# A change to a kernel

A Trainium2 kernel in raw Bass. Each change is traced through the code before it is run; then its result is given, and at the end why.

## The inputs

From the reference program:

~~~python
kernel_name = 'mk_decoder_postln_d2_seqx_r4_a55b09'
~~~

The reference program's inputs, by name, type and shape:

~~~text
x: float32 [4, 1024, 256]
ctx_1024: float32 [4, 77, 256]
L0_attn_rel_pos: float32 [1]
L0_attn_Wq: float32 [256, 256]
L0_attn_Wk: float32 [256, 256]
L0_attn_Wv: float32 [256, 256]
L0_attn_Wo: float32 [256, 256]
L0_xattn_W_out: float32 [256, 256]
L0_xattn_b_out: float32 [256]
L0_ffn_router_w: float32 [256, 64]
L0_ffn_router_b: float32 [64]
L0_ffn_w1: float32 [64, 256, 64]
L0_ffn_b1: float32 [64, 64]
L0_ffn_w2: float32 [64, 64, 256]
L0_ffn_b2: float32 [64, 256]
L0_ffn_sw1: float32 [2, 256, 512]
L0_ffn_sb1: float32 [2, 512]
L0_ffn_sw2: float32 [2, 512, 256]
L0_ffn_sb2: float32 [2, 256]
L1_attn_w_q: float32 [64, 256]
L1_attn_w_k: float32 [64, 256]
L1_attn_w_v: float32 [64, 256]
L1_attn_w_o: float32 [256, 64]
L1_attn_gate: float32 [1]
L1_attn_memory: float32 [64, 64]
L1_attn_memory_norm: float32 [64]
L1_xattn_W_q: float32 [256, 256]
L1_xattn_W_k: float32 [256, 256]
L1_xattn_W_v: float32 [256, 256]
L1_xattn_W_o: float32 [256, 256]
L1_xattn_b_o: float32 [256]
L1_ffn_router_w: float32 [8, 256]
L1_ffn_w_gate: float32 [8, 512, 256]
L1_ffn_w_up: float32 [8, 512, 256]
L1_ffn_w_down: float32 [8, 256, 512]
~~~

## The kernel

This version passes the check below. Parts that the changes do not touch are left out, as marked.

~~~python
from contextlib import ExitStack
import numpy as np
import concourse.bass as bass
from concourse import mybir
F32 = mybir.dt.float32
ALU = mybir.AluOpType
ACT = mybir.ActivationFunctionType
AX = mybir.AxisListType
P = 128
NB, SEQ, DM = 4, 1024, 256
NT = NB * SEQ
KC = DM // P
# ... lines 13 to 18 left out
STEPS = SEQ // P
LN_EPS = 1e-5
CLIP = 1e-6
E0, H0, HS, ES = 64, 64, 512, 2
E1, H1, K1 = 8, 512, 2
K0 = 8
R0 = 2 * P
PAIRS0 = (NT * K0 // R0 + E0) // 2
# ... lines 27 to 40 left out
def take(nc, sems, name):
    sems.append(nc.alloc_semaphore(name))
    return sems[-1]
class Step:
    def __init__(self, eng, sem):
        self.eng, self.sem, self.n = eng, sem, 0
    def __call__(self, ins):
        self.n += 1
        ins.then_inc(self.sem, 1)
        self.eng.wait_ge(self.sem, self.n)
# ... lines 51 to 68 left out
    ("sc", 1, 1), ("mix", 0, 1), ("wo", 0, 0),
    ("sc", 1, 2), ("pv", 1, 1), ("up", 0, 0),
    ("sc", 1, 3), ("wo", 0, 1), ("cwt", 2, 0), ("pv", 1, 2), ("wout", 1, 0), ("b2", 2, 0), ("b2", 2, 1),
    ("pv", 1, 3), ("wout", 1, 1), ("ln1", 0, 0),
]
SEQUENCE1 = [
    ("x1t", 2, 0), ("x1t", 2, 1), ("wout", 3, 0), ("wout", 3, 1), ("q", 2, 0), ("rank", 4, 0), ("q", 2, 1),
    ("ln2", 3, 0), ("put", 4, 0), ("lqk", 1, 0), ("mx", 2, 0), ("lv", 1, 0), ("sig", 1, 0), ("x2t", 3, 0),
    ("mx", 2, 1), ("x2t", 3, 1), ("kvt", 1, 0), ("rt", 3, 0), ("mx", 2, 2), ("tri", 1, 0), ("tri", 1, 1),
    ("mx", 2, 3), ("num", 1, 0), ("num", 1, 1), ("top", 3, 0), ("mt", 2, 0), ("up", 1, 0),
    ("sc", 2, 0), ("ct", 1, 0), ("x0t", 0, 0), ("x0t", 0, 1),
    ("sc", 2, 1), ("wo", 1, 0), ("wo", 1, 1), ("pv", 2, 0),
# ... lines 81 to 87 stand in the diff
    plan = Banks(prep_jobs + bank_jobs(order), {"wide": ["w"], "narrow": [0, 1, 2, 3]})
    score_scale = 1.0 if first else float(XD) ** -0.5
    E = experts
    R, K = (R0, K0) if first else (R1, K1)
    TS = NB * P
    with ExitStack() as ctx:
        def sb(name, shape, dt=F32):
            return ctx.enter_context(nc.sbuf_tensor(f"{name}_{layer}", shape, dt))
        def sem(name):
            return take(nc, sems, f"{name}_{layer}")
        wide = ctx.enter_context(nc.psum_tensor(f"wide_{layer}", [P, 4, 512], F32))
        psum = {k: ctx.enter_context(nc.psum_tensor(f"bank{k}_{layer}", [P, 512], F32)) for k in range(4)}
        psum["w"] = wide
        ident = sb("ident", [P, P])
# ... lines 102 to 119 left out
        z2 = [sb("z2", [P, NB, DM])]
# ... lines 121 to 135 left out
        before = sb("before", [P, P])
# ... lines 137 to 144 left out
        counts = sb("counts", [P, NB + 1, E])
        place = sb("place", [P, NB, E])
        slot = sb("slot", [P, NB, K])
        if first:
            xt = sb("xt", [P, 2, KC, TS])
            wqk = sb("wqk", [P, KC, 2 * DM])
            wv = sb("wv", [P, KC, DM])
            wo = sb("wo", [P, KC, DM])
            scale_qk = sb("scale_qk", [P, 4, P])
            decay_s = sb("decay_s", [P, 2])
            block_mask = sb("block_mask", [P, P])
            state_mask = sb("state_mask", [P, 2, 4, RD])
            router_b = sb("router_b", [P, E])
            b2 = sb("b2", [E, DM])
            sb2 = sb("sb2", [P, 2, DM])
            qk = sb("qk", [P, 4, TS])
# ... lines 161 to 167 stand in the diff
            state = sb("state", [P, NB, 2, 4, RD])
            ot = sb("ot", [P, KC, TS])
            x2s = sb("x2s", [P, NB, DM])
            rest = sb("rest", [P, NB, E])
            cw = sb("cw", [P, NB, E])
            cwt = sb("cwt", [E, TS])
            qt = x1t
        else:
            xt = sb("xt", [P, KC, TS])
            wlin = sb("wlin", [P, KC, 3, MEM])
            wo = sb("wo", [P, DM])
# ... lines 179 to 203 left out
            placed = sb("placed", [P, NB, K1, E])
# ... lines 205 to 221 left out
        sent_rows = [sem(f"sent_rows{k}") for k in range(1 if first else 2)]
        mask_done = sem("mask_done")
        slot_done = sem("slot_done")
        scattered = [sem(f"scattered{k}") for k in range(3 if first else 2)]
        if first:
            cw_done = sem("cw_done")
            sent_cols = sem("sent_cols")
            sent_place, sent_cw = sem("sent_place"), sem("sent_cw")
            blank = [sem(f"blank{i}") for i in range(STEPS)]
# ... lines 231 to 234 left out
        def filled(eng, job):
            k, use = plan.place[job]
            eng.wait_ge(full[k], use + 1)
            return psum[k]
        def emptied(eng, job):
            k, use = plan.place[job]
            eng.wait_ge(free[k], use + 1)
# ... lines 242 to 245 left out
        def blanks(i):
            most = [(NB * P * K0 * (n + 1) // R0 + E - 1) // 8 + 1 for n in range(STEPS)]
            return range(most[i - 1] if i else 0, most[i])
        def clearing(n):
            if n < 3:
                return [(0, at) for at in blanks(0)[(n * 10 + 2) // 3:((n + 1) * 10 + 2) // 3]]
            return [(n - 2, at) for at in blanks(n - 2)] if n - 2 < STEPS else []
        loads = [(ident[:], d["ident"]), (head_mask[:], d["head_mask"]), (causal[:], d["causal"]),
# ... lines 254 to 256 left out
        if first:
            loads += [(wqk[:, :, 0:DM], col(d["wq"])), (wqk[:, :, DM:], col(d["wk"])), (wv[:], col(d["wv"])),
                      (wo[:], col(d["wo"])), (scale_qk[:, 0:2], d["decay_q"]), (decay_s[:], d["decay_s"]),
                      (block_mask[:], d["block_mask"]),
                      (router_b[:], d["router_b"].broadcast_to([P, E])), (b2[:], d["b2"]),
                      (sb2[:], d["sb2"]),
                      (ctx_rows, d["ctx"].rearrange("b k n -> k b n"))]
        else:
            loads += [(wlin[:, :, 0], col(d["wq1"])), (wlin[:, :, 1], col(d["wk1"])), (wlin[:, :, 2], col(d["wv1"])),
                      (wq[:], col(d["wq"])), (wk[:], col(d["wk"])), (wv[:], col(d["wv"])),
                      (mem_norm[:], d["mem_norm_rows"]), (gate[:], d["gate"]), (iota[:], d["iota"])]
            for h in range(2):
                rows_h = slice(h * MEM, (h + 1) * MEM)
                loads += [(wo[rows_h], d["wo1"]), (memory[rows_h, 0:MEM], d["memory"]),
# ... lines 271 to 277 stand in the diff
                span = slice(i * P, (i + 1) * P)
                sp.dma_start(x[:, i % 2], src[:, span, :].rearrange("b s n -> s b n")).then_inc(x_in[i % 2], 16)
            def load_t(i):
                span = slice(i * P, (i + 1) * P)
                if first:
                    for b in range(NB):
                        sp.dma_start(xt[:, i % 2, :, b * P:(b + 1) * P],
                                     src_t[b, :, span].rearrange("(c p) n -> p c n", p=P)).then_inc(xt_in[i % 2], 16)
            load(0)
            load_t(0)
            for dst_ap, src_ap in loads:
                sp.dma_start(dst_ap, src_ap).then_inc(consts, 16)
# ... lines 290 to 295 left out
            for n in range(STEPS + 3):
                i = n - 2 if first else n - 3
                if first:
                    for k, at in clearing(n):
                        sp.dma_start(lists[at * 8 * R0:(at + 1) * 8 * R0, :].rearrange("(p t) n -> p t n", p=P),
                                     zero[:].unsqueeze(1).broadcast_to([P, 8 * R0 // P, DM])).then_inc(blank[k], 16)
# ... lines 302 to 306 left out
                if first and 1 <= i <= STEPS:
                    sp.wait_ge(slot_done, i)
                    sp.dma_start(route[i - 1, 0], place[:].rearrange("p b e -> p (b e)")).then_inc(sent_place, 16)
                if 0 <= i < STEPS:
                    span = slice(i * P, (i + 1) * P)
                    if first:
                        emptied(sp, ("x2t", i, 0))
                        emptied(sp, ("x2t", i, 1))
                        for b in range(NB):
                            at = b * SEQ + i * P
                            sp.dma_start(dst_t[:, at:at + P].rearrange("(c p) n -> p c n", p=P),
                                         x2t[:, :, b * P:(b + 1) * P]).then_inc(sent_cols, 16)
                        sp.wait_ge(cw_done, i + 1)
                        sp.dma_start(route[i, 1], cw[:].rearrange("p b e -> p (b e)")).then_inc(sent_cw, 16)
                        emptied(sp, ("b2", i, 0))
                        emptied(sp, ("b2", i, 1))
                        sp.dma_start(out_rows[span], x2s[:]).then_inc(sent_rows[0], 16)
                    else:
                        sp.wait_ge(x2_done, NB * (i + 1))
                        sp.dma_start(out_rows[span], x2[:, i % 2]).then_inc(sent_rows[i % 2], 16)
# ... lines 327 to 334 left out
            for k, done in enumerate(sent_rows):
                sp.wait_ge(done, 16 * len(range(k, STEPS, len(sent_rows))))
            if first:
                sp.wait_ge(sent_cols, 64 * STEPS)
                sp.wait_ge(sent_place, 16 * STEPS)
                sp.wait_ge(sent_cw, 16 * STEPS)
        @block.gpsimd
        def _(pool):
# ... lines 343 to 363 left out
            for stage, i, part_no in order:
# ... lines 365 to 373 left out
                if stage == "put" and first and i < STEPS - 1:
                    pool.wait_ge(slot_done, i + 1)
                    pool.wait_ge(blank[i], 16 * len(blanks(i)))
                    for b in range(NB):
                        for k in range(0, 5) if part_no == 0 else range(5, K0):
                            pool.indirect_dma_start(
                                out=lists, out_offset=bass.IndirectOffsetOnAxis(ap=slots[:, b, i, k:k + 1], axis=0),
                                in_=z2[i % 3][:, b, :], in_offset=None).then_inc(scattered[i % 3], 16)
                if stage == "put" and not first:
                    pool.wait_ge(slot_done, i + 1)
                    for b in range(NB):
                        for k in range(K1):
                            pool.indirect_dma_start(
                                out=lists, out_offset=bass.IndirectOffsetOnAxis(ap=slots[:, b, i, k:k + 1], axis=0),
                                in_=x2[:, i % 2, b, :], in_offset=None).then_inc(scattered[i % 2], 16)
            if not first:
# ... lines 390 to 397 stand in the diff
            def move(out, in_, job):
                empties(nc.scalar.activation(out, in_, ACT.Copy), job)
            if not first:
                act.wait_ge(consts, 16 * len(loads))
                nc.scalar.activation(small[:, 0:1], gate[:], ACT.Exp, scale=-1.0).then_inc(gate_exp, 1)
            for job in order:
                stage, i, p = job
                pair = slice(2 * p, 2 * p + 2)
                if stage in ("v", "kt"):
                    ps = filled(act, job)
                    move((v if stage == "v" else kr)[:, pair], ps[:].rearrange("p (b n) -> p b n", b=2), job)
                if stage == "mix":
                    ps = filled(act, job)
                    move(ot[:, :, p * 2 * P:(p + 1) * 2 * P], ps[:].rearrange("p (c n) -> p c n", c=KC), job)
                if stage in ("x0t", "x1t", "x2t"):
                    out = {"x0t": xt, "x1t": x1t, "x2t": x2t}[stage]
                    ps = filled(act, job)
                    if stage == "x2t" and first and i:
                        act.wait_ge(sent_cols, 64 * i)
# ... lines 417 to 451 left out
                if stage == "ln2":
                    act.wait_ge(rstd[1], i + 1)
                    if not first and i >= 2:
                        act.wait_ge(scattered[i % 2], 16 * NB * K1 * (i // 2))
                        act.wait_ge(sent_rows[i % 2], 16 * (i // 2))
                    for b in range(NB):
                        nc.scalar.activation(z2[i % 3][:, b] if first else x2[:, i % 2, b], z2[i % len(z2)][:, b], ACT.Identity,
                                             bias=rs[:, 1, 3, b:b + 1], scale=rs[:, 1, 1, b:b + 1])\
                            .then_inc(x2_done, 1)
        @block.vector
        def _(dve):
# ... lines 463 to 494 left out
            make(nc.vector.tensor_reduce(sel_at[:], ident[:].rearrange("p (r n) -> p n r", r=4)[:, 0:4], AX.X, ALU.add))
# ... lines 496 to 498 left out
            make(nc.vector.memset(counts[:], 0.0))
# ... lines 500 to 537 left out
            for job in order:
# ... lines 539 to 598 left out
                if stage == "wout":
                    dve.wait_ge(x1b_done, i + 1)
                    ago = 3 if first else 1
                    if i >= ago:
                        dve.wait_ge(x2_done, NB * (i + 1 - ago))
                        if first:
                            emptied(dve, ("b2", i - ago, 1))
                            filled(dve, ("x2t", i - ago, 1))
                            dve.wait_ge(scattered[i % 3], 16 * NB * K0 * (i // 3))
                    norm_sums(1, job, z2[i % ago], x1b[:, i % ahead])
# ... lines 609 to 642 left out
                if stage == "top" and first:
# ... lines 644 to 648 left out
                    if i:
                        dve.wait_ge(sent_cw, 16 * i)
                    nc.vector.tensor_tensor(cw[:], rest[:], tsum[:, 1].unsqueeze(2).broadcast_to([P, NB, E]),
                                            ALU.mult).then_inc(cw_done, 1)
                    for b in range(NB):
                        ins = nc.vector.tensor_tensor(counts[:, b + 1], counts[:, b], chosen[:, b], ALU.add)
                        if b < NB - 1:
                            step(ins)
                    ins.then_inc(mask_done, 1)
                if stage == "top" and not first:
# ... lines 659 to 668 left out
                    for b in range(NB):
                        ins = nc.vector.tensor_tensor(counts[:, b + 1], counts[:, b], chosen[:, b], ALU.add)
                        if b < NB - 1:
                            step(ins)
                    ins.then_inc(mask_done, 1)
                if stage == "rank":
# ... lines 675 to 690 left out
                    if first and i:
                        dve.wait_ge(sent_place, 16 * i)
# ... lines 693 to 698 left out
                    step(nc.vector.tensor_tensor(base[:], base[:], book[:, 1], ALU.add))
                    step(nc.vector.tensor_tensor(late[:], late[:], book[:, 2].unsqueeze(1)
                                                 .broadcast_to([P, NB, E]), ALU.mult))
                    step(nc.vector.tensor_tensor(place[:], place[:], late[:], ALU.add))
                    if first:
                        step(nc.vector.tensor_tensor(place[:], place[:], chosen[:], ALU.mult))
                        for b in range(NB):
                            ins = nc.vector.max(slot[:, b], place[:, b])
                        step(ins)
                    else:
                        step(nc.vector.tensor_tensor(placed[:], hot[:],
# ... lines 710 to 717 stand in the diff
                        dve.wait_ge(sent_rows[0], 16 * i)
                    pair = slice(2 * p, 2 * p + 2)
                    empties(nc.vector.tensor_tensor(x2s[:, pair], ps[:].rearrange("p (b n) -> p b n", b=2),
                                                    z2[i % 3][:, pair], ALU.add), job)
        @block.tensor
        def _(pe):
            mm, tr = nc.tensor.matmul, nc.tensor.transpose
            def take_bank(job):
                k, use = plan.place[job]
                if use:
                    pe.wait_ge(free[k], use)
# ... lines 729 to 749 left out
            for job in order:
# ... lines 751 to 770 left out
                if stage == "kt":
                    for a in range(2, 4):
                        emptied(pe, ("qk", i, a))
                    for bb in range(2):
                        for c in range(KC):
                            ins = tr(out[:, (bb * KC + c) * P:(bb * KC + c + 1) * P], qk[:, 2 + c, toks(2 * p + bb)],
                                     ident[:])
# ... lines 778 to 824 left out
                if stage in ("x0t", "x1t", "x2t"):
# ... lines 826 to 829 left out
                    for bb in range(2):
                        b = 2 * p + bb
                        of = x[:, i % 2, b] if stage != "x2t" else z2[i % 3][:, b] if first else x2[:, i % 2, b]
                        for c in range(KC):
                            ins = tr(out[:, (bb * KC + c) * P:(bb * KC + c + 1) * P], of[:, c * P:(c + 1) * P], ident[:])
# ... lines 835 to 847 left out
                if stage == "kvt":
                    pe.wait_ge(sig_done, i + 1)
                    emptied(pe, ("lv", i, 0))
                    for n, of in enumerate((sig[:, 1, 0], sig[:, 1, 1], vt[:, 0:P], vt[:, P:])):
                        ins = tr(out[:, n * P:(n + 1) * P], of, ident[:])
# ... lines 853 to 885 left out
                if stage == "ct":
                    pe.wait_ge(comb_done, 2 * (i + 1))
                    for b in range(2):
                        ins = tr(out[:, b * P:(b + 1) * P], comb[:, 2 * b:2 * b + 2].rearrange("p b n -> p (b n)"),
                                 ident[:])
# ... lines 891 to 917 left out
                if stage == "mt":
                    emptied(pe, ("mx", i, NB - 1))
                    for b in range(NB):
                        ins = tr(out[:, toks(b)], peak[:, b], ident[:])
# ... lines 922 to 961 left out
                if stage == "rank":
                    pe.wait_ge(mask_done, i + 1)
                    mm(out[:, 0:NB * E], before[:], chosen[:].rearrange("p b e -> p (b e)"), start=True, stop=False)
                    ins = mm(out[:, 0:NB * E], ones_sq[:], counts[:, 0:NB].rearrange("p b e -> p (b e)"), start=False,
                             stop=True)
                    ins = mm(out[:, NB * E:(NB + 2) * E].rearrange("p (a e) -> p a e", a=2), ones_sq[:],
                             counts[:, 0::NB], start=True, stop=True)
                    fills(ins, job)
                if stage == "cwt":
                    pe.wait_ge(cw_done, i + 1)
                    for b in range(NB):
                        ins = tr(out[0:E, toks(b)], cw[:, b], ident[:])
                    fills(ins, job)
                if stage == "b2":
                    emptied(pe, ("cwt", i, 0))
# ... lines 977 to 982 stand in the diff
def feed_order():
    begun = (PAGES_OF_STEP[0] + 1) // 2
    order, unit, eighth = [], [0], [0]
    def units(n):
        for _ in range(n):
            if unit[0] <= TOTAL:
                order.append(("unit", unit[0]))
                if unit[0] and unit[0] % UNITS == 0:
                    order.append(("base", unit[0] // UNITS - 1))
                unit[0] += 1
    def sums(n):
        for _ in range(n):
            if eighth[0] < STEPS * K0 and ("base", eighth[0] // K0) in order:
                order.append(("sum", eighth[0]))
                if eighth[0] >= K0 and eighth[0] % K0 == 4:
                    order.append(("norm", eighth[0] // K0 - 1))
# ... lines 999 to 1003 left out
            order.append(("weigh", j - 1))
        if j < begun:
            units(1 if j % 6 == 5 else 0)
        else:
            units((j - begun + 1) * 3 // 4 - (j - begun) * 3 // 4)
        if j >= begun + 2:
            sums(1)
    while unit[0] <= TOTAL:
        units(1)
        sums(1)
    sums(STEPS * K0)
# ... lines 1015 to 1021 stand in the diff
    with ExitStack() as ctx:
        def sb(name, shape, dt=F32):
            return ctx.enter_context(nc.sbuf_tensor(f"e_{name}", shape, dt))
        def sem(name):
            return take(nc, sems, f"e_{name}")
        def bank(name):
            return ctx.enter_context(nc.psum_tensor(f"e_{name}", [P, 512], F32))
        xp = [bank(f"xp{h}") for h in range(2)]
        hp = bank("hp")
        yp = [bank(f"yp{h}") for h in range(2)]
        sp_h = bank("sp_h")
        sp_y = [bank(f"sp_y{k}") for k in range(2)]
        picked = spare[:, 0:NG * NB * DM].rearrange("p (g b n) -> p g b n", g=NG, b=NB)
        acc = [spare[:, n:n + NB * DM].rearrange("p (b n) -> p b n", b=NB) for n in (4096, 5120, 7168)]
        same = last_x2.rearrange("p b n -> p (b n)").rearrange("p (b k e) -> p b k e", b=2, k=K0)
        ident = sb("ident", [P, P])
        routed = sb("routed", [P, 2, 2, NB * E0])
        slots_f = sb("slots_f", [P, NB, STEPS, K0])
        tile_no = sb("tile_no", [P, NB * K1])
        w2 = sb("w2", [P, E0, DM + 1])
        b1 = sb("b1", [P, 2, E0 // 2])
# ... lines 1043 to 1049 left out
        w1s = sb("w1s", [P, NW, 2, KC, H0])
# ... lines 1051 to 1053 left out
        passed = y[:].rearrange("p a b c n -> p (a b c n)")[:, 0:2 * STEPS * E0].rearrange("p (h n) -> p h n", h=2)
        sw1 = sb("sw1", [P, KC, ES * HS])
        sw2 = sb("sw2", [P, UNITS, DM])
        sb1 = sb("sb1", [P, UNITS])
# ... lines 1058 to 1064 left out
        w2_in = sem("w2_in")
# ... lines 1066 to 1077 left out
        acc_first = [sem(f"acc_first{k}") for k in range(NA)]
        acc_in = [sem(f"acc_in{k}") for k in range(NA)]
# ... lines 1080 to 1083 left out
        weighed = sem("weighed")
        routed_in = [sem(f"routed_in{k}") for k in range(2)]
        stats_done, mv_done, ve_done, rstd = sem("stats_done"), sem("mv_done"), sem("ve_done"), sem("rstd")
        out_done = sem("out_done")
        stored = [sem(f"stored{k}") for k in range(NA)]
        ready = sem("ready")
        loads = [(sw1[:, :, e * HS:(e + 1) * HS], d["sw1"][e].rearrange("(c p) n -> p c n", p=P)) for e in range(ES)]
        loads += [(sw2[:], d["sw2"].rearrange("e (c p) n -> p (e c) n", p=P)), (sb1[:], d["sb1"])]
        loads2 = [(ident[:], d["ident"]), (tile_no[:], d["tile_no"].rearrange("p b k -> p (b k)"))]
        for h in range(2):
            for q in range(2):
                loads2.append((b1[h * H0:(h + 1) * H0, q], d["b1"][q * H0:(q + 1) * H0, :]))
# ... lines 1096 to 1102 stand in the diff
        def _(sp):
            def load_shared(s):
                for b in range(NB):
                    at = b * SEQ + s * P
                    sp.dma_start(sx[:, s % 2, :, b * P:(b + 1) * P],
                                 src_t[:, at:at + P].rearrange("(c p) n -> p c n", p=P)).then_inc(sx_in[s % 2], 16)
            def load_pair(j):
                if j >= NX:
                    for h in range(2):
                        sp.wait_ge(x_full[h], j - NX + 1)
                for h in range(2):
                    sp.dma_start(x[:, j % NX, h], rows_of(lists, 2 * j + h)).then_inc(x_in[j % NX], 16)
            def store_pair(j):
# ... lines 1116 to 1136 stand in the diff
            for kind, n in order:
                if kind == "pair":
                    if n + NX < PAIRS:
                        load_pair(n + NX)
                    if n:
                        store_pair(n - 1)
                if kind == "weigh" and n % 6 == 0 and n // 6 + 1 < STEPS:
                    sp.wait_ge(weighed, n)
                    load_route(n // 6 + 1)
                if kind == "unit" and n and n % UNITS == 0 and shared < STEPS:
                    sp.wait_ge(sh_full, n)
                    load_shared(shared)
                    shared += 1
            store_pair(PAIRS - 1)
            for n in range(NY):
                sp.wait_ge(sent[n], 32 * len(range(n, PAIRS, NY)))
        @block.gpsimd
        def _(pool):
            for b in range(NB):
                for k in range(K0):
# ... lines 1157 to 1162 stand in the diff
            def scale(s):
                pool.wait_ge(mv_done, s + 1)
                nc.gpsimd.tensor_tensor(mv[:, s % 2, :, 2], mv[:, s % 2, :, 1], eps[:], ALU.add).then_inc(ve_done, 1)
                pool.wait_ge(ve_done, s + 1)
                nc.gpsimd.tensor_tensor(mv[:, s % 2, :, 3], mv[:, s % 2, :, 2], half[:], ALU.pow).then_inc(rstd, 1)
            def store(s):
                pool.wait_ge(out_done, s + 1)
                pool.dma_start(out_by_step[s * P:(s + 1) * P], acc[s % NA]).then_inc(stored[s % NA], 16)
            def load_base(s):
                pool.wait_ge(stored[s % NA], 16 * (s // NA))
                pool.dma_start(acc[s % NA], by_step[s * P:(s + 1) * P]).then_inc(acc_in[s % NA], 16)
            for c in range(STEPS * K0):
                s, k = c // K0, c % K0
# ... lines 1176 to 1182 left out
                if s >= 2 and k == 3 and s - 2 + NA < STEPS:
                    load_base(s - 2 + NA)
# ... lines 1185 to 1194 left out
            for k in range(NA):
                pool.wait_ge(stored[k], 16 * len(range(k, STEPS, NA)))
        def turn_out(move, eng, h, j):
            eng.wait_ge(x_full[h], j + 1)
            move(xt[:, j % 2, h].rearrange("p c (t n) -> p t c n", t=2),
                 xp[h][:].rearrange("p (t c n) -> p t c n", t=2, c=KC)).then_inc(xt_done[h], 1)
        @block.scalar
        def _(act):
            def move(out, in_):
                return nc.scalar.activation(out, in_, ACT.Copy)
            def rows_out(j):
                if j >= NY:
                    act.wait_ge(sent[j % NY], 32 * (j // NY))
# ... lines 1208 to 1213 stand in the diff
                    act.wait_ge(sh_full, n + 1)
                    nc.scalar.activation(sh[:, n % 2], sp_h[:], ACT.Silu, bias=sb1[:, n % UNITS:n % UNITS + 1])\
                        .then_inc(sh_done, 1)
                if kind == "pair":
                    if n == 0:
                        turn_out(move, act, 1, 0)
                    if n + 1 < PAIRS:
                        turn_out(move, act, 1, n + 1)
                    act.wait_ge(h_full, n + 1)
                    act.wait_ge(staged, 4 * (n + 1))
                    nc.scalar.activation(ht[:, n % 2], hp[:, 0:R0], ACT.Silu, bias=w2s[:, n % NW, DM:DM + 1])\
# ... lines 1225 to 1229 left out
        @block.vector
        def _(dve):
            step = [0]
            def work(ins):
                step[0] += 1
                ins.then_inc(plan, 1)
                dve.wait_ge(plan, step[0])
            def stage(j):
                if j >= NW:
                    dve.wait_ge(y_full, 2 * (j - NW) + 2)
                for h in range(2):
                    lanes = slice(h * H0, (h + 1) * H0)
                    e = dve.value_load(plan_i[0:1, j, h:h + 1], min_val=0, max_val=E0 - 1)
                    nc.vector.tensor_copy(w1s[:, j % NW, h], w1[:, :, bass.ds(e * H0, H0)]).then_inc(staged, 1)
# ... lines 1244 to 1249 stand in the diff
            work(nc.vector.tensor_scalar(number[:, 1:2], tile_no[:, 0:1], 2.0, 1.0, ALU.mult, ALU.add))
            ends = page_ends[:].rearrange("p s e -> p (s e)")
            for h in range(2):
                ins = nc.vector.tensor_scalar(passed[:, h], ends, number[:, h:h + 1], None, ALU.is_le)
            work(ins)
            work(nc.vector.tensor_reduce(sums[:], passed, AX.X, ALU.add))
            work(nc.vector.tensor_copy(of_page_i[:, 0], sums[:]))
            work(nc.vector.tensor_scalar(of_page_i[:, 1], of_page_i[:, 0], E0 - 1, None, ALU.bitwise_and))
            work(nc.vector.tensor_copy(of_page[:], of_page_i[:, 1]))
            dve.wait_ge(turned, 1)
            work(nc.vector.tensor_copy(plan_i[:], hp[0:1, 0:2 * P].rearrange("p (h n) -> p n h", h=2)))
            assert step[0] == PLANNED, step
            def begin():
                dve.wait_ge(w2_in, 32)
                nc.vector.tensor_copy(w2[:].rearrange("p (g q) n -> p q g n", q=2)[:, :, :, DM], b1[:]).then_inc(plan, 1)
                dve.wait_ge(plan, PLANNED + 1)
                dve.wait_ge(w_in, 16)
                stage(0)
                turn_out(nc.vector.tensor_copy, dve, 0, 0)
            for kind, n in order:
# ... lines 1270 to 1275 left out
                if kind == "weigh":
# ... lines 1277 to 1281 left out
                    else:
                        dve.wait_ge(put, 16 * NB * K0)
                    if n % 6 == 0:
                        dve.wait_ge(routed_in[s % 2], 16 * (s // 2 + 1))
                    if part == 0:
                        ins = nc.vector.tensor_tensor(same, place.unsqueeze(2).broadcast_to([P, 2, K0, E0]),
                                                      slots_f[:, pair, s].unsqueeze(3).broadcast_to([P, 2, K0, E0]),
                                                      ALU.is_equal)
                    elif part == 1:
                        ins = nc.vector.tensor_tensor(same, same, cw.unsqueeze(2).broadcast_to([P, 2, K0, E0]), ALU.mult)
# ... lines 1292 to 1294 left out
                if kind == "base":
                    dve.wait_ge(acc_in[n % NA] if n >= NA else acc_first[n], 16 * max(n // NA, 1))
                    dve.wait_ge(sy_full, n + 1)
                    for k in range(2):
                        pair = slice(2 * k, 2 * k + 2)
                        ins = nc.vector.tensor_tensor(acc[n % NA][:, pair], sp_y[k][:].rearrange("p (b n) -> p b n", b=2),
                                                      acc[n % NA][:, pair], ALU.add)
                    ins.then_inc(sy_used, 1)
                if kind == "sum":
                    s, k = n // K0, n % K0
# ... lines 1305 to 1310 left out
                    for b in range(NB):
                        ins = nc.vector.scalar_tensor_tensor(out=acc[s % NA][:, b], in0=picked[:, n % NG, b],
                                                             scalar=weights[:, b, s, k:k + 1], in1=acc[s % NA][:, b],
                                                             op0=ALU.mult, op1=ALU.add)
                    ins.then_inc(summed, 1)
                    if k == K0 - 1:
# ... lines 1317 to 1319 left out
                        for b in range(NB):
                            ins = nc.vector.bn_stats(stats[:, b], acc[s % NA][:, b])
# ... lines 1322 to 1328 left out
                if kind == "norm":
                    dve.wait_ge(rstd, n + 1)
                    for b in range(NB):
                        ins = nc.vector.tensor_scalar(acc[n % NA][:, b], acc[n % NA][:, b], mv[:, n % 2, b, 0:1],
                                                      mv[:, n % 2, b, 3:4], ALU.subtract, ALU.mult)
                    ins.then_inc(out_done, 1)
        @block.tensor
        def _(pe):
            mm, tr = nc.tensor.matmul, nc.tensor.transpose
            def rows_in(j):
                pe.wait_ge(x_in[j % NX], 32 * (j // NX + 1))
                for h in range(2):
                    if j:
                        pe.wait_ge(xt_done[h], j)
                    for t in range(2):
                        for c in range(KC):
                            ins = tr(xp[h][:, (t * KC + c) * P:(t * KC + c + 1) * P],
                                     x[:, j % NX, h, t, c * P:(c + 1) * P], ident[:])
                    ins.then_inc(x_full[h], 1)
            def inward(j):
# ... lines 1349 to 1353 left out
                for c in range(KC):
                    for h in range(2):
                        ins = mm(hp[h * H0:(h + 1) * H0, 0:R0], w1s[:, j % NW, h, c], xt[:, j % 2, h, c],
                                 start=c == 0, stop=c == KC - 1)
                ins.then_inc(h_full, 1)
            def outward(j):
                pe.wait_ge(h_done, j + 1)
                for t in range(2):
                    for h in range(2):
                        lanes = slice(h * H0, (h + 1) * H0)
# ... lines 1364 to 1369 left out
            def shared_in(n):
# ... lines 1371 to 1373 left out
                if n:
                    pe.wait_ge(sh_done, n)
                for c in range(KC):
                    ins = mm(sp_h[:], sw1[:, c, u * P:(u + 1) * P], sx[:, s % 2, c], start=c == 0, stop=c == KC - 1)
                ins.then_inc(sh_full, 1)
            def shared_out(n):
                s, u = n // UNITS, n % UNITS
                pe.wait_ge(sh_done, n + 1)
                if u == 0 and s:
                    pe.wait_ge(sy_used, s)
                for b in range(NB):
                    ins = mm(sp_y[b // 2][:, b % 2 * DM:(b % 2 + 1) * DM], sh[:, n % 2, b * P:(b + 1) * P], sw2[:, u],
# ... lines 1386 to 1391 stand in the diff
                ins = tr(hp[0:1, h * P:(h + 1) * P], of_page[:, h:h + 1], ident[:])
            ins.then_inc(turned, 1)
            pe.wait_ge(consts, 16 * len(loads))
            for kind, n in order:
                if kind == "unit":
                    if n < TOTAL:
                        shared_in(n)
                    if n:
                        shared_out(n - 1)
                if kind == "pair":
                    if n == 0:
                        pe.wait_ge(plan, PLANNED)
# ... lines 1404 to 1435 left out
def gated_phase(nc, sems, d, wg, wu, w_in, lists, page_ends, results, slots, weights, src, dst):
    HC = H1 // P
    I32 = mybir.dt.int32
    NX, NY, NG, NA, NW = 3, 3, 4, 3, 3
    UNITS1 = STEPS * NB
    order = gated_order()
    with ExitStack() as ctx:
        def sb(name, shape, dt=F32):
            return ctx.enter_context(nc.sbuf_tensor(f"d_{name}", shape, dt))
        def sem(name):
            return take(nc, sems, f"d_{name}")
        def bank(name):
            return ctx.enter_context(nc.psum_tensor(f"d_{name}", [P, 512], F32))
# ... lines 1449 to 1451 left out
        ident = sb("ident", [P, P])
        tile_no = sb("tile_no", [P, NB * K1])
# ... lines 1454 to 1465 left out
        acc = sb("acc", [P, NA, NB, DM])
# ... lines 1467 to 1480 left out
        acc_in = [sem(f"acc_in{k}") for k in range(NA)]
# ... lines 1482 to 1485 left out
        out_done, stored = sem("out_done"), [sem(f"stored{k}") for k in range(NA)]
        loads = [(ident[:], d["ident"]), (tile_no[:], d["tile_no"].rearrange("p b k -> p (b k)"))]
        PLANNED = 6
        by_step = src.rearrange("(b s) n -> s b n", b=NB)
        block = ctx.enter_context(nc.Block())
        def page(dram, T):
            return dram[T * R1:(T + 1) * R1, :]
        @block.sync
        def _(sp):
# ... lines 1495 to 1498 left out
            def load_base(s):
                if s >= NA:
                    sp.wait_ge(stored[s % NA], 16 * NB * (s // NA))
                sp.dma_start(acc[:, s % NA], by_step[s * P:(s + 1) * P]).then_inc(acc_in[s % NA], 16)
# ... lines 1503 to 1510 left out
            for s in range(NA):
                load_base(s)
            for kind, n in order:
# ... lines 1514 to 1520 left out
                if kind == "out":
                    s, b = n // NB, n % NB
                    if b == 1 and s and s - 1 + NA < STEPS:
                        load_base(s - 1 + NA)
                    sp.wait_ge(out_done, n + 1)
                    at = b * SEQ + s * P
                    sp.dma_start(dst[at:at + P, :], acc[:, s % NA, b]).then_inc(stored[s % NA], 16)
            for k in range(NA):
                sp.wait_ge(stored[k], 16 * NB * len(range(k, STEPS, NA)))
            for k in range(NY):
                sp.wait_ge(sent[k], 16 * len(range(k, PAGES1, NY)))
        @block.gpsimd
# ... lines 1533 to 1559 left out
        @block.scalar
# ... lines 1561 to 1573 left out
        @block.vector
        def _(dve):
# ... lines 1576 to 1582 left out
            work(nc.vector.tensor_scalar(passed[:], page_ends[:].rearrange("p s e -> p (s e)"), tile_no[:, 0:1], None,
# ... lines 1584 to 1602 left out
            dve.wait_ge(w_in, 48)
            stage(0)
            for kind, n in order:
# ... lines 1606 to 1617 left out
                if kind == "sum":
                    s, b = n // NB, n % NB
                    sum_of = acc[:, s % NA, b]
                    if b == 0:
                        dve.wait_ge(acc_in[s % NA], 16 * (s // NA + 1))
# ... lines 1623 to 1633 left out
                if kind == "norm":
                    s, b = n // NB, n % NB
                    dve.wait_ge(rstd, n + 1)
                    nc.vector.tensor_scalar(acc[:, s % NA, b], acc[:, s % NA, b], mv[:, n % 4, 0:1], mv[:, n % 4, 3:4],
                                            ALU.subtract, ALU.mult).then_inc(out_done, 1)
        @block.tensor
        def _(pe):
            mm, tr = nc.tensor.matmul, nc.tensor.transpose
            wd_flat = wd[:].rearrange("p a n -> p (a n)")
            def rows_in(T):
# ... lines 1644 to 1646 left out
                for c in range(KC):
                    ins = tr(xp[:, c * P:(c + 1) * P], x[:, T % NX, c * P:(c + 1) * P], ident[:])
# ... lines 1649 to 1675 left out
            tr(hp[0:1, 0:P], of_page[:], ident[:]).then_inc(turned, 1)
# ... lines 1677 to 1685 left out
def decoder(nc, a, out):
    def scratch(name, shape):
        return nc.dram_tensor(name, shape, F32, kind="Internal").ap()
    res1, res1_t = scratch("res1", [NT, DM]), scratch("res1_t", [DM, NT])
    lists0, results0 = scratch("lists0", [ROWS0, DM]), scratch("results0", [ROWS0, DM])
    mid = scratch("mid", [NT, DM])
    route0 = scratch("route0", [STEPS, 2, P, NB * E0])
    res2 = scratch("res2", [NT, DM])
    layer0 = {k: a[k] for k in ("ident", "head_mask", "causal", "ctx_t", "ctx", "decay_q", "decay_s", "block_mask", "before",
                                "ones_sq")}
    layer0.update(wq=a["L0_wq"], wk=a["L0_wk"], wv=a["L0_wv"], wo=a["L0_wo"], wout=a["L0_wout"], bout=a["L0_bout"],
                  router=a["L0_router"], router_b=a["L0_router_b"], b2=a["L0_b2"], sb2=a["L0_sb2"])
    layer1 = {k: a[k] for k in ("ident", "head_mask", "ctx_t", "causal", "iota", "before", "ones_sq")}
    layer1.update(wq1=a["L1_mq"], wk1=a["L1_mk"], wv1=a["L1_mv"], wo1=a["L1_mo"], gate=a["L1_gate"],
                  memory=a["L1_memory"], mem_norm=a["L1_norm"], mem_norm_rows=a["L1_norm_rows"],
                  wq=a["L1_wq"], wk=a["L1_wk"], wv=a["L1_wv"], wout=a["L1_wout"], bout=a["L1_bout"],
                  router=a["L1_router"])
    with ExitStack() as ctx:
        big = ctx.enter_context(nc.sbuf_tensor("big", [P, 4 * 4096], F32))
        sems = []
        def end_phase():
            nc.clear_and_free_semaphores(sems)
            nc.all_engine_barrier()
            sems.clear()
        w_in = ctx.enter_context(nc.semaphore("w_in"))
        page_ends0 = ctx.enter_context(nc.sbuf_tensor("page_ends0", [P, STEPS, E0], F32))
        slots0 = ctx.enter_context(nc.sbuf_tensor("slots0", [P, NB, STEPS, K0], mybir.dt.uint32))
        weights0 = ctx.enter_context(nc.sbuf_tensor("weights0", [P, NB, STEPS, K0], F32))
        page_ends1 = ctx.enter_context(nc.sbuf_tensor("page_ends1", [P, STEPS, E1], F32))
        slots1 = ctx.enter_context(nc.sbuf_tensor("slots1", [P, NB, STEPS, K1], mybir.dt.uint32))
        weights1 = ctx.enter_context(nc.sbuf_tensor("weights1", [P, NB, STEPS, K1], F32))
        halves = [big[:, n * 8192:(n + 1) * 8192] for n in range(2)]
        as_cols = [t.rearrange("p (c n) -> p c n", c=KC) for t in halves]
        def load_layer0(sp):
            sp.dma_start(as_cols[0], a["L0_w1"].rearrange("(c p) n -> p c n", p=P)).then_inc(w_in, 16)
# ... lines 1721 to 1733 stand in the diff
        end_phase()
        gated_phase(nc, sems, dict(wd=a["L1_wd"], ident=a["ident"], tile_no=a["dest"]), as_cols[0], as_cols[1], w_in,
                    lists0, page_ends1, results0, slots1, weights1, res2, out)
def shape_constants():
    gamma = 1.0 - 2.0 ** (-5.0 - np.arange(RH))
    at = np.arange(P)
    diff = at[None, :] - at[:, None]
    table = np.where(diff >= 0, gamma[:, None, None] ** np.maximum(diff, 0), 0.0) * RD ** -0.5
    return {
        "ident": np.eye(P),
        "head_mask": at[:, None] // XD == np.arange(P // XD)[None, :],
# ... lines 1745 to 1755 left out
        "tile_no": np.broadcast_to(np.arange(ROWS1), (P, ROWS1)),
        "dest": at[:, None, None] + np.arange(NB)[None, :, None] * SEQ + np.arange(K1)[None, None, :] * NT,
# ... lines 1758 to 1760 left out
def kernel(**inputs):
# ... lines 1762 to 1764 left out
    laid = {
        "x": t["x"], "x_t": t["x"].transpose(0, 2, 1), "ctx": t["ctx_1024"], "ctx_t": t["ctx_1024"].transpose(0, 2, 1),
        "L0_wq": t["L0_attn_Wq"], "L0_wk": t["L0_attn_Wk"], "L0_wv": t["L0_attn_Wv"], "L0_wo": t["L0_attn_Wo"],
        "L0_wout": t["L0_xattn_W_out"].T, "L0_bout": np.broadcast_to(t["L0_xattn_b_out"], (P, DM)),
        "L0_router": t["L0_ffn_router_w"], "L0_router_b": t["L0_ffn_router_b"].reshape(1, E0),
        "L0_w1": t["L0_ffn_w1"].transpose(1, 0, 2).reshape(DM, E0 * H0),
        "L0_b1": t["L0_ffn_b1"].reshape(E0 // 2, P).T,
        "L0_w2": t["L0_ffn_w2"].reshape(E0 * H0, DM), "L0_b2": t["L0_ffn_b2"],
        "L0_sw1": t["L0_ffn_sw1"], "L0_sb1": t["L0_ffn_sb1"].reshape(ES * HS // P, P).T,
        "L0_sw2": t["L0_ffn_sw2"], "L0_sb2": np.broadcast_to(t["L0_ffn_sb2"], (P, ES, DM)),
# ... lines 1775 to 1795 left out
~~~

## The check

Each version is built for the chip and then run in the instruction-level simulator with its race detector on. The run must end, and the outputs must be finite and agree with the reference within bounds. A version can fail by a data race, a semaphore race, a deadlock, NaN or inf, wrong values, a read of memory that it has not written, or a refusal by the build. The simulator fills memory that was never written with NaN and refuses most reads of bytes that still belong to an earlier tile.

## Change 1, to the kernel above

~~~diff
--- before.py
+++ after.py
@@ -81,7 +81,7 @@
     ("sc", 2, 2), ("ln1", 1, 0), ("pv", 2, 1), ("sc", 2, 3), ("pv", 2, 2), ("pv", 2, 3),
 ]
 def attention_phase(nc, sems, layer, d, src, src_t, dst, dst_t, experts, prefetch, lists, slots, weights, page_ends,
-                    spare=None, route=None):
+                    spare=None, route=None, block=None):
     first = layer == 0
     order = steady(SEQUENCE0 if first else SEQUENCE1)
     prep_jobs = [] if first else [(("key", b, 0), "narrow") for b in range(NB)]
@@ -161,7 +161,7 @@
             v = sb("v", [P, NB, DM])
             kr = sb("kr", [P, NB, DM])
             prob = spare[:, 0:4096].rearrange("p (h n) -> p h n", h=2)
-            z2 += [spare[:, n:n + 1024].rearrange("p (b n) -> p b n", b=NB) for n in (6144, 7168)]
+            z2 = [spare[:, n:n + 1024].rearrange("p (b n) -> p b n", b=NB) for n in (7168, 6144)] + z2
             zero = sb("zero", [P, DM])
             ctx_rows = prob[0:CTX, 0, 0:NB * DM].rearrange("k (b n) -> k b n", b=NB)
             total = sb("total", [P, NB, 2, RD])
@@ -271,7 +271,8 @@
                           (memory[rows_h, MEM:], d["mem_norm"])]
         READY = 31
         POOL_READY = 5 if first else 2
-        block = ctx.enter_context(nc.Block())
+        if block is None:
+            block = ctx.enter_context(nc.Block())
         @block.sync
         def _(sp):
             def load(i):
@@ -390,8 +391,6 @@
                 for k in range(2):
                     pool.wait_ge(scattered[k], 16 * NB * K1 * len(range(k, STEPS, 2)))
             else:
-                for k in range(3):
-                    pool.wait_ge(scattered[k], 16 * NB * K0 * len(range(k, STEPS - 1, 3)))
                 pool.wait_ge(blank[STEPS - 1], 16 * len(blanks(STEPS - 1)))
         @block.scalar
         def _(act):
@@ -710,8 +709,9 @@
                                                      place[:].unsqueeze(2).broadcast_to([P, NB, K1, E]), ALU.mult))
                         step(nc.vector.tensor_reduce(slot[:], placed[:], AX.X, ALU.add))
                     nc.vector.tensor_copy(slots[:, :, i, :], slot[:]).then_inc(slot_done, 1)
-                    dve.wait_ge(mask_done, i + 1)
-                    step(nc.vector.tensor_copy(counts[:, 0], counts[:, NB]))
+                    if i + 1 < STEPS:
+                        dve.wait_ge(mask_done, i + 1)
+                        step(nc.vector.tensor_copy(counts[:, 0], counts[:, NB]))
                 if stage == "b2":
                     ps = filled(dve, job)
                     if i:
@@ -977,6 +977,12 @@
                     for bb in range(2):
                         ins = mm(out[:, bb * DM:(bb + 1) * DM], cwt[:, toks(2 * p + bb)], b2[:], start=True, stop=True)
                     fills(ins, job)
+        if first:
+            put_of = [(scattered[k], 16 * NB * K0 * len(range(k, STEPS - 1, 3))) for k in range(3)]
+            over = [(sent_rows[0], 16 * STEPS), (sent_cols, 64 * STEPS), (sent_place, 16 * STEPS),
+                    (sent_cw, 16 * STEPS), (slot_done, STEPS), put_of[2]]
+            over += [(blank[k], 16 * len(blanks(k))) for k in range(STEPS)]
+            return over, put_of[:2]
 UNITS = ES * HS // P
 TOTAL = STEPS * UNITS
 PAGES_OF_STEP = [(NB * P * K0 * (s + 1)) // R0 + E0 - 1 for s in range(STEPS)]
@@ -1015,7 +1021,7 @@
     order.append(("norm", STEPS - 1))
     return order
 def feed_phase(nc, sems, d, w1, w_in, lists, page_ends, results, slots, weights, last_x2, last_slots, src, src_t, dst,
-               spare, route):
+               spare, route, block, over, put_before):
     I32 = mybir.dt.int32
     PAIRS, NX, NW, NY, NG, NA = PAIRS0, 3, 3, 2, 4, 3
     order = feed_order()
@@ -1096,7 +1102,9 @@
         PLANNED = 8
         by_step = src.rearrange("(b s) n -> s b n", b=NB)
         out_by_step = dst.rearrange("(b s) n -> s b n", b=NB)
-        block = ctx.enter_context(nc.Block())
+        def begin_here(eng):
+            for of_before, count in over:
+                eng.wait_ge(of_before, count)
         def rows_of(dram, at):
             return dram[at * R0:(at + 1) * R0, :].rearrange("(p t) n -> p t n", t=2)
         @block.sync
@@ -1116,21 +1124,29 @@
                 for h in range(2):
                     sp.wait_ge(y_done[h], j + 1)
                     sp.dma_start(rows_of(results, 2 * j + h), y[:, j % NY, h]).then_inc(sent[j % NY], 16)
+            def load_acc(s):
+                sp.dma_start(acc[s], by_step[s * P:(s + 1) * P]).then_inc(acc_first[s], 16)
+            def load_w2(h):
+                sp.dma_start(w2[h * H0:(h + 1) * H0, :, 0:DM], d["w2"].rearrange("(e p) n -> p e n", p=H0))\
+                    .then_inc(w2_in, 16)
+            begin_here(sp)
             load_shared(0)
             for a, b in loads:
                 sp.dma_start(a, b).then_inc(consts, 16)
             for a, b in loads2:
                 sp.dma_start(a, b).then_inc(consts2, 16)
-            for s in range(NA):
-                sp.dma_start(acc[s], by_step[s * P:(s + 1) * P]).then_inc(acc_first[s], 16)
+            load_w2(0)
             load_shared(1)
-            for h in range(2):
-                sp.dma_start(w2[h * H0:(h + 1) * H0, :, 0:DM], d["w2"].rearrange("(e p) n -> p e n", p=H0))\
-                    .then_inc(w2_in, 16)
+            for s in range(2):
+                load_acc(s)
+            load_w2(1)
             def load_route(s):
                 sp.dma_start(routed[:, s % 2], route[s].rearrange("a p n -> p a n")).then_inc(routed_in[s % 2], 16)
             load_route(0)
             shared = 2
+            for of_before, count in put_before:
+                sp.wait_ge(of_before, count)
+            load_acc(2)
             sp.wait_ge(put, 16 * NB * K0)
             for j in range(NX):
                 load_pair(j)
@@ -1157,6 +1173,7 @@
                     pool.indirect_dma_start(
                         out=lists, out_offset=bass.IndirectOffsetOnAxis(ap=last_slots[:, b, k:k + 1], axis=0),
                         in_=last_x2[:, b, :], in_offset=None).then_inc(put, 16)
+            begin_here(pool)
             nc.gpsimd.memset(half[:], -0.5)
             nc.gpsimd.memset(eps[:], LN_EPS).then_inc(ready, 1)
             pool.wait_ge(ready, 1)
@@ -1208,6 +1225,7 @@
                 for h in range(2):
                     act.wait_ge(y_full, 2 * j + h + 1)
                     move(y[:, j % NY, h], yp[h][:].rearrange("p (t n) -> p t n", t=2)).then_inc(y_done[h], 1)
+            begin_here(act)
             act.wait_ge(consts, 16 * len(loads))
             for kind, n in order:
                 if kind == "unit" and n < TOTAL:
@@ -1244,6 +1262,7 @@
                     nc.vector.tensor_copy(w2s[lanes, j % NW],
                                           w2[lanes].rearrange("p e n -> p (e n)")[:, bass.ds(e * (DM + 1), DM + 1)])\
                         .then_inc(staged, 1)
+            begin_here(dve)
             work(nc.vector.tensor_copy(slots_f[:], slots[:]))
             dve.wait_ge(consts2, 16 * len(loads2))
             nc.vector.tensor_scalar(number[:, 0:1], tile_no[:, 0:1], 2.0, None, ALU.mult)
@@ -1386,6 +1405,7 @@
                              start=u == 0 and b % 2 == 0, stop=u == UNITS - 1, skip_group_check=True)
                 if u == UNITS - 1:
                     ins.then_inc(sy_full, 1)
+            begin_here(pe)
             pe.wait_ge(consts2, 16 * len(loads2))
             pe.wait_ge(plan, PLANNED - 1)
             for h in range(2):
@@ -1721,13 +1741,14 @@
         def load_layer1(sp):
             for t, name in zip(as_cols, ("L1_wg", "L1_wu")):
                 sp.dma_start(t, a[name].rearrange("(c p) n -> p c n", p=P)).then_inc(w_in, 16)
-        attention_phase(nc, sems, 0, layer0, a["x"], a["x_t"], res1, res1_t, E0, load_layer0, lists0, slots0, weights0,
-                        page_ends0, halves[1], route0)
-        end_phase()
-        last_x2 = halves[1][:, 6144:7168].rearrange("p (b n) -> p b n", b=NB)
-        feed_phase(nc, sems, dict(w2=a["L0_w2"], b1=a["L0_b1"], ident=a["ident"], tile_no=a["dest"], sw1=a["L0_sw1"],
-                                  sw2=a["L0_sw2"], sb1=a["L0_sb1"]), as_cols[0], w_in, lists0, page_ends0, results0,
-                   slots0, weights0, last_x2, slots0[:, :, STEPS - 1], res1, res1_t, mid, halves[1], route0)
+        with nc.Block() as block:
+            over, put_before = attention_phase(nc, sems, 0, layer0, a["x"], a["x_t"], res1, res1_t, E0, load_layer0, lists0, slots0, weights0,
+                            page_ends0, halves[1], route0, block)
+            last_x2 = halves[1][:, 6144:7168].rearrange("p (b n) -> p b n", b=NB)
+            feed_phase(nc, sems, dict(w2=a["L0_w2"], b1=a["L0_b1"], ident=a["ident"], tile_no=a["dest"], sw1=a["L0_sw1"],
+                                      sw2=a["L0_sw2"], sb1=a["L0_sb1"]), as_cols[0], w_in, lists0, page_ends0, results0,
+                       slots0, weights0, last_x2, slots0[:, :, STEPS - 1], res1, res1_t, mid, halves[1], route0,
+                       block, over, put_before)
         end_phase()
         attention_phase(nc, sems, 1, layer1, mid.rearrange("(b s) n -> b s n", b=NB), None, res2, None, E1, load_layer1,
                         lists0, slots1, weights1, page_ends1)
~~~

### Trace

1. The hunks, in order.
 - `attention_phase` gains a `block=None` parameter.
 - `z2` becomes [spare 7168, spare 6144, sb `z2`]. It was [sb, 6144, 7168].
 - A Block is opened only when none is passed in.
 - Pool's tail loses its three `scattered` waits and keeps the `blank[STEPS-1]` wait.
 - DVE does the `counts[:, 0]` carry only when `i + 1 < STEPS`.
 - Layer 0 returns `over` and `put_of[:2]`.
 - `feed_phase` takes the block and both lists, and defines `begin_here`.
 - The SP loads are reordered: `w2` in halves, `acc[0..1]` early, `acc[2]` after `put_before`.
 - `begin_here` is added on SP, Pool, ACT, DVE and PE. On Pool it stands after the `put` loop.
 - `decoder` runs both phases in one Block, without the `end_phase()` (clear plus all-engine barrier) between them.

2. z2 rotation. STEPS = 1024/128 = 8. Step 0 uses z2[0] = spare 7168..8191, step 1 uses z2[1] = spare 6144..7167, and step 2 uses z2[2] = the sb tensor. Step 7 uses z2[7 % 3] = z2[1] = spare 6144. `last_x2 = halves[1][:, 6144:7168]` is the same range, so the last rows are looked up in the right place. `prob` ends at 4096, so it does not meet them. The sizes and the number of buffers are unchanged.

3. Scatter counts. Pool scatters steps 0..6 inside attention. `range(0,7,3)` = 0,3,6 gives 3, `range(1,7,3)` = 1,4 gives 2, and `range(2,7,3)` = 2,5 gives 2. Each step issues 4*8 = 32 DMAs of +16, so `scattered[k]` ends at 1536, 1024 and 1024. `put_of` has exactly these totals. `put_of[2]` guards the sb tensor that the feed phase's allocations may overlay, and it is in `over`. `scattered[0]` covers the read of spare 7168 at step 6. That range is `acc[2]`, and `load_acc(2)` follows the `put_before` waits. This closes.

4. Does `acc[0]` or `acc[1]` collide? They lie in spare 4096..6143. No printed attention buffer is placed there, and SP waits `over` first. `picked` is spare 0..4095, over `prob`. Step 7's `sent_rows[0]` reaching 128 implies that b2 was finished, and b2 comes after the probabilities. `same` covers `last_x2`, and DVE waits `put` at 16*NB*K0 = 512 before using it. This closes.

5. PSUM reuse. Feed banks overlay attention banks. PE passes `begin_here` only after `sent_rows`, `sent_cols` and `slot_done = 8`. `sent_rows` followed `emptied` of both b2 jobs, `sent_cols` followed both x2t jobs, and slots follow the rank bank's read. A remaining bank reader of step 7 would be upstream of these. This closes on the printed lines.

6. The counts carry. After step 7 no later "rank" or "top" reads `counts[:, 0]`. PE's rank matmul of step 7 reads counts, and `place` and `slot` come from its result, so `slot_done = 8` implies that read is over. This closes.

7. Does any wait in `over` exceed its total? `sent_rows[0]`: 8*16 = 128. `sent_cols`: 4*16*8 = 512 = 64*8. `sent_place`: i runs 1..8 in the SP loop, whose last trip is n = 10, i = 8, so 128. `sent_cw`: 128. `slot_done`: 8. `blank[k]`: SP issues `clearing(n)` for n up to 9, giving blanks 0..7. All are reachable, so there is no deadlock here.

8. Pool at the junction. Attention's tail is now only `pool.wait_ge(blank[STEPS - 1], ...)`. The next Pool instructions are the feed phase's loop with `ap=last_slots[:, b, k:k + 1]` and `in_=last_x2[:, b, :]`, incrementing `put`. Only after those 32 DMAs does `begin_here(pool)` wait for `slot_done` 8. Who writes their inputs? `last_slots` is `slots0[:, :, 7]`, written by DVE's `tensor_copy(slots[:, :, i, :], slot[:]).then_inc(slot_done, 1)` at step 7. `last_x2` is written by ACT's ln2 of step 7, with `.then_inc(x2_done, 1)`.

9. Does Pool wait for either? Its attention scatter has `stage == "put" and first and i < STEPS - 1`, so its last printed wait is `slot_done` 7 at i = 6. Step 7's put skips both the wait and the DMAs. Formerly the barrier in `end_phase()` ordered the two engines, and it is gone.

10. Does `blank[7]` order it transitively? SP issues blanks(7) in trip n = 9, before that trip's own waits. Trip n = 8 has i = 6 and waits `slot_done` 6, b2 of step 6 and `cw_done` 7. None of these says that rank of step 7 ran. Trip n = 9 waits `slot_done` 7, and trip n = 10 waits `slot_done` 8. Both waits come after the blank DMAs are issued. So `blank[7]` complete says nothing about slots of step 7 or ACT's last ln2.

11. Could Pool's other step-7 work close it? Lines 365 to 373 are left out. The visible dependency is that ACT's ln2 waits `rstd[1] = i + 1` before it writes x2, so whatever engine makes `rstd`, x2 comes afterwards, and rank later still. If Pool makes it, as in the feed phase, that instruction precedes the ACT write and gives no order the other way. A hidden wait there is not ruled out, but the preceding version had no need of one.

12. Consequence. Pool can issue the 32 scatters before DVE has written `slots0[:, :, 7]`. This pair, the DMA read against the DVE write, has no semaphore between its two accesses. The Trainium skill's architecture page says that engines run in parallel and synchronise only through semaphores. The early offsets would also be unwritten bytes, so an unwritten or out-of-bounds read is the rival symptom.

13. Remaining places. `load_w2` keeps two increments of 16, and DVE waits 32. `acc_first[s]` still gets 16 each. Lists are read by `load_pair` after `put`, `put_before` and `over`, so all scatters are covered. Whether one Block accepts a second function per engine is builder behaviour that is not printed.

14. Weighing. The waits placed on four engines cover the overlaid memory. On Pool the final scatter runs ahead of its own `begin_here`, and no printed wait orders it after slots of step 7. The detector is expected to report this unordered pair as a data race. An unwritten read of the slots is second.

Verdict before the run: it fails with a data race (chance of passing: 10 in 100).

### Result

The version failed with a data race.

~~~text
RaceCondition: Single-core race (core 0)
READ(slots0) without proper synchronization with prior op WRITE(slots0) which is DVE instruction #719, but this READ is only synchronized with DVE instructions through #675.
Prior Instruction I-2899 : DVE TensorCopy wait:S[dve_step_0]>=263 out=[dt.uint32@slots0_set+56:[[256, 128], [64, 4], [1, 8]]] in=[dt.float32@slot_0_set:[[32, 128], [1, 32]]]  update:S[slot_done_0]++1
Current Instruction I-8467 :  PL DMACopy out=[dt.float32@lists0_set:[[256, 49152], [1, 256]]] in=[dt.float32@big_set+14336:[[16384, 128], [1, 256]], dt.uint32@slots0_set+56:[[256, 128], [1, 1]], R[Pool_last_index_8465]] queue=qPoolDynamic mode=Copy oob_is_err=True cce_op=AluOpType.bypass single_packet=False ant_dge_precooked=False  update:S[e_put]+=16
~~~

## Trying a fix

Steps 8 to 12 found it: Pool DMA I-8467 reads `slots0` at +56 (step 7) and `big` at 14336, `last_x2`. DVE I-2899 updates `slot_done_0`, but Pool is ordered only through DVE #675, not #719. Pool's attention tail must wait `slot_done` 8 before `put`.

~~~diff
--- before.py
+++ after.py
@@ -393,4 +393,5 @@
             else:
                 pool.wait_ge(blank[STEPS - 1], 16 * len(blanks(STEPS - 1)))
+                pool.wait_ge(slot_done, STEPS)
         @block.scalar
         def _(act):
~~~

The DVE copy of step 7 raises `slot_done` to 8, so the offsets are written before the 32 scatters. Its routing is computed from the normalised rows, so ACT's `z2[1]` write comes earlier too, as for steps 0 to 6. Nothing before that count needs `put`, so no deadlock follows. The remaining risk is a race over reused memory in the joined phases that this fault hid, perhaps at a left-out line. Chance of passing: 85 in 100.

The patched version passed the check.

The run confirms that one Pool wait on `slot_done` 8 ahead of the `put` loop is enough for the check; the patched version was not run on a chip. It cures the fault and gives up no part of the change: the scatters still precede `begin_here(pool)`. That ACT's write comes earlier too rests in part on left-out lines of rank and top. The joined phases showed no further fault. Moving `begin_here(pool)` ahead of the `put` loop would also order the scatters after `slot_done` 8, but it would hold them for more than their inputs need (not run).

## Why change 1 failed

Before the change, `end_phase()` with its `nc.all_engine_barrier()` ordered the last writes of the attention phase before the `put` scatters. Neither the waits behind the loop nor a count that an earlier step already satisfies can replace it.

The rule is on the Trainium skill's architecture page: engines run in parallel and synchronise only through semaphores. A chip could scatter by unwritten or partly written offsets, so it could be harmed too (not run).

The trace in hindsight. The forecast was right. Steps 8 to 10 decided it.
Step 9 is false in "its last printed wait is `slot_done` 7": that is the last printed `slot_done` wait; the waits on `blank[6]` and `blank[7]` come after it. Step 10 covers the latter, so the finding stands.
Step 11 rested on left-out lines; the message, "only synchronized with DVE instructions through #675", settles that no hidden wait covered #719. The ACT write of `z2[1]` is not named by the message. The single-Block doubt of step 13 is settled by the patched version, which passed with both phases in one Block.

To carry over. When a barrier between two phases is replaced by waits at the head of each engine's part, check every instruction placed before those waits. Find an order, for example one through semaphores, direct or by way of another engine, after the last write of each of its inputs and after the last earlier use of the bytes that it writes. An order after the last step that the engine happened to handle is not enough.
